# Last batch's query/key projection and attention scores rewritten as three-term split float32r matmuls, with the operand splitting spread over VectorE and GpSimd and the scratch buffers shared

A Trainium2 kernel in raw Bass, reviewed for correctness before it was run.

## The reference

~~~python
import numpy as np
import jax
import jax.numpy as jnp
def _softmax(x, axis=-1):
    return jax.nn.softmax(x, axis=axis)
def _gelu(x):
    return jax.nn.gelu(x, approximate=True)
def _silu(x):
    return jax.nn.silu(x)
def _sigmoid(x):
    return jax.nn.sigmoid(x)
def _layernorm(x, axis=-1, eps=1e-05):
    m = jnp.mean(x, axis=axis, keepdims=True)
    v = jnp.var(x, axis=axis, keepdims=True)
    return (x - m) / jnp.sqrt(v + eps)
def _scatter_add(tgt, idx, src, axis=0):
    return tgt.at[idx].add(src)
def _segment_sum(src, seg, n):
    return jax.ops.segment_sum(src, seg, n)
kernel_name = 'mk_xattn_ffn_d1_seqx_r4_86066b'
def setup_inputs(seed: int=0):
    np.random.seed(seed)
    _w = jnp.asarray
    def _rec_inputs():
        import jax
        import jax.numpy as jnp
        _rk = jax.random.key(seed)
        x = 7.22e-05 + 1 * jax.random.normal(jax.random.fold_in(_rk, 1), (4, 512, 512), jnp.float32)
        _lenS = 512 - jax.random.randint(jax.random.fold_in(_rk, 7), (4,), 0, max(1, 512 // 4) + 1, jnp.int32)
        _lenS2 = 512 - jax.random.randint(jax.random.fold_in(_rk, 8), (4,), 0, max(1, 512 // 4) + 1, jnp.int32)
        _ctx_1024P = jax.random.normal(jax.random.fold_in(_rk, 11), (4, 16, 256), jnp.float32)
        _ctx_1024c = jax.random.dirichlet(jax.random.fold_in(_rk, 511), 0.3 * jnp.ones((16,), jnp.float32), (4, 512))
        _ctx_1024t = jnp.einsum('bsk,bkd->bsd', _ctx_1024c, _ctx_1024P)
        _ctx_1024t = _ctx_1024t * jax.lax.rsqrt(jnp.mean(jnp.square(_ctx_1024t)) + 1e-12) * 0.953939
        ctx_1024 = 2.81802e-05 + 1.00001 * (_ctx_1024t + 0.3 * jax.random.normal(jax.random.fold_in(_rk, 611), (4, 512, 256), jnp.float32))
        return (x, ctx_1024)
    x, ctx_1024 = _rec_inputs()
    def _L0_xattn_setup():
        import jax, jax.numpy as jnp
        import numpy as np
        key = jax.random.key(seed)
        ks = jax.random.split(key, 6)
        B, L, N, C, D = (8, 128, 512, 256, 128)
        return {'teacher_logits': jax.random.normal(ks[0], (B, L, N), dtype=jnp.float32), 'teacher_features': jax.random.normal(ks[1], (B, N, C), dtype=jnp.float32), 'Wq': jax.random.normal(ks[2], (D, C), dtype=jnp.float32) * (1.0 / np.sqrt(C)), 'bq': jnp.zeros((D,), dtype=jnp.float32), 'Wk': jax.random.normal(ks[3], (D, C), dtype=jnp.float32) * (1.0 / np.sqrt(C)), 'bk': jnp.zeros((D,), dtype=jnp.float32)}
    _L0_xattn_all = _L0_xattn_setup()
    _L0_xattn_in = {k: v for k, v in _L0_xattn_all.items() if k in ('Wq', 'bq', 'Wk', 'bk')}
    del _L0_xattn_all
    def _L0_ffn_setup():
        import jax, jax.numpy as jnp
        import numpy as np
        EPS = 1e-08
        def _bit_quant(w):
            scale = jnp.maximum(jnp.mean(jnp.abs(w)), EPS)
            w_ternary = jnp.clip(jnp.round(w / scale), -1.0, 1.0)
            return w + jax.lax.stop_gradient(w_ternary - w)
        key = jax.random.key(seed)
        k = jax.random.split(key, 5)
        emb, dff = (512, 2048)
        B, S = (4, 512)
        x = jax.random.normal(k[0], (B, S, emb), dtype=jnp.float32)
        w1 = jax.random.normal(k[1], (dff, emb), dtype=jnp.float32) * 0.02
        b1 = jax.random.normal(k[2], (dff,), dtype=jnp.float32) * 0.02
        w2 = jax.random.normal(k[3], (emb, dff), dtype=jnp.float32) * 0.02
        b2 = jax.random.normal(k[4], (emb,), dtype=jnp.float32) * 0.02
        return {'x': x, 'w1': w1, 'b1': b1, 'w2': w2, 'b2': b2}
    _L0_ffn_all = _L0_ffn_setup()
    _L0_ffn_in = {k: v for k, v in _L0_ffn_all.items() if k in ('w1', 'b1', 'w2', 'b2')}
    del _L0_ffn_all
    return {'x': x, 'ctx_1024': ctx_1024, 'L0_xattn_Wq': _L0_xattn_in['Wq'], 'L0_xattn_bq': _L0_xattn_in['bq'], 'L0_xattn_Wk': _L0_xattn_in['Wk'], 'L0_xattn_bk': _L0_xattn_in['bk'], 'L0_ffn_w1': _L0_ffn_in['w1'], 'L0_ffn_b1': _L0_ffn_in['b1'], 'L0_ffn_w2': _L0_ffn_in['w2'], 'L0_ffn_b2': _L0_ffn_in['b2']}
def reference(x, ctx_1024, L0_xattn_Wq, L0_xattn_bq, L0_xattn_Wk, L0_xattn_bk, L0_ffn_w1, L0_ffn_b1, L0_ffn_w2, L0_ffn_b2):
    import jax
    import jax.numpy as jnp
    def _L0_xattn_ref(teacher_logits, teacher_features, Wq, bq, Wk, bk):
        import jax, jax.numpy as jnp
        import numpy as np
        query = jnp.einsum('bnc,dc->bnd', teacher_features, Wq) + bq
        key = jnp.einsum('bnc,dc->bnd', teacher_features, Wk) + bk
        energy = jnp.einsum('bnd,bmd->bnm', query, key)
        attention = jax.nn.softmax(energy, axis=-1)
        x_m = jnp.einsum('bln,bmn->blm', teacher_logits, attention)
        return x_m
    def _L0_ffn_ref(x, w1, b1, w2, b2):
        import jax, jax.numpy as jnp
        import numpy as np
        EPS = 1e-08
        def _bit_quant(w):
            scale = jnp.maximum(jnp.mean(jnp.abs(w)), EPS)
            w_ternary = jnp.clip(jnp.round(w / scale), -1.0, 1.0)
            return w + jax.lax.stop_gradient(w_ternary - w)
        w1q = _bit_quant(w1)
        w2q = _bit_quant(w2)
        h = jnp.einsum('bsd,fd->bsf', x, w1q) + b1
        h = jax.nn.gelu(h, approximate=False)
        return jnp.einsum('bsf,df->bsd', h, w2q) + b2
    x = x + _L0_xattn_ref(_layernorm(x, axis=-1), ctx_1024, L0_xattn_Wq, L0_xattn_bq, L0_xattn_Wk, L0_xattn_bk)
    x = x + _L0_ffn_ref(_layernorm(x, axis=-1), L0_ffn_w1, L0_ffn_b1, L0_ffn_w2, L0_ffn_b2)
    return x
_drawn_inputs = setup_inputs
def setup_inputs(seed=0):
    import zlib
    import numpy as np
    out = dict(_drawn_inputs(seed))
    spreads = {'L0_xattn_bq': (0.0, 0.1), 'L0_xattn_bk': (0.0, 2.0)}
    factors = {'L0_ffn_b1': 57.884, 'L0_ffn_b2': 64.0}
    for name, (base, spread) in spreads.items():
        noise = np.random.default_rng([zlib.crc32(name.encode()), seed]).standard_normal(out[name].shape)
        drawn = base * np.exp(spread * noise) if base else spread * noise
        out[name] = jnp.asarray(drawn.astype(out[name].dtype))
    for name, factor in factors.items():
        out[name] = (out[name] * factor).astype(out[name].dtype)
    return out
~~~

## The kernel before

This version passed the check below.

Parts that the change does not touch are left out, as marked.

~~~python
from contextlib import ExitStack
import concourse.bass as bass
from concourse import mybir
from concourse.alu_op_type import AluOpType as ALU
ACT = mybir.ActivationFunctionType
AX = mybir.AxisListType
F32 = mybir.dt.float32
F16 = mybir.dt.float16
U8 = mybir.dt.uint8
I32 = mybir.dt.int32
LN_SCALE = 2.0 ** 10
PROB_SCALE = 2.0 ** 15
HIDDEN_TOP = 2.0 ** 14
LN_EPS = 1e-5
QUANT_EPS = 1e-8
WARM_UP = 10
ROUND = 1.5 * 2.0 ** 23
def xattn_ffn(nc, x, ctx_in, Wq, bq, Wk, bk, w1, b1, w2, b2, out):
    B, L, D = x.shape
    C = ctx_in.shape[2]
    H = Wq.shape[0]
    F = w1.shape[0]
    P = 128
    NT = L // P
    NC = C // P
    ND = D // P
    NF = F // P
    Q = 4
    R = P // Q
    NCH = 8
    WN = F * D // P
    CH = WN // NCH
    GROUPS = NF // 4
    EARLY = 2
    LAST = B - 1
    B1, W1, W2 = 0, 1, 2
    assert ctx_in.shape[1] == L and D == L and H == P and D == ND * P and B == 4
    with ExitStack() as stack:
        def sb(name, shape, dt=F32):
            return stack.enter_context(nc.sbuf_tensor(name, shape, dt))
        def sem(name):
            return stack.enter_context(nc.semaphore(name))
# ... lines 43 to 45 left out
        w1T = sb("w1T", [P, NF, ND, P], F16)
        x2T = sb("x2T", [P, 2, 2, 2, ND, L // 2], F16)
        gT_hi = sb("gT_hi", [P, NF, L], F16)
        gT_lo = sb("gT_lo", [P, NF, L], F16)
        xn = sb("xn", [P, NT, D])
        probs = sb("probs", [P, NT, D])
        x2n = sb("x2n", [P, NT, D])
        W_raw = x2n[:, 0:2, 0:C]
        W_columns = W_raw.rearrange("p s (i k) -> p s k i", k=NC)
        ctx_sb = sb("ctx_sb", [P, L // R, C // Q])
        ctx0_rows = ctx_sb[:].rearrange("p a b -> p (a b)").rearrange("p (t c) -> p t c", t=NT)
        ctx0_columns = ctx0_rows.rearrange("p t (i k) -> p t k i", k=NC)
        ctxT = sb("ctxT", [P, NC, L])
        qkT = sb("qkT", [P, 2, L])
        WT = sb("WT", [P, 2, NC, H])
        abs_out = sb("abs_out", [P, CH], U8)
        b2_sb = sb("b2_sb", [P, D])
        ident = sb("ident", [P, P])
        ones = sb("ones", [P, P])
        b1_rows = ones[0:NF]
        b1_col = sb("b1_col", [P, NF])
        b1_abs = sb("b1_abs", [P, NF])
        bqk = sb("bqk", [P, 2])
        bound = sb("bound", [P, 1])
        h_scale = sb("h_scale", [P, 1])
        h_unscale = sb("h_unscale", [P, 1])
        abs_sum = sb("abs_sum", [P, 2, NCH])
        abs_row = sb("abs_row", [P, 3])
        scale = sb("scale", [P, 2])
        inv_scale = sb("inv_scale", [P, 2])
        stats = sb("stats", [P, NT, 6])
# ... lines 77 to 92 left out
        ST = 2 * NT * D
# ... lines 94 to 97 left out
        N_TERNARY = 4
        def x2_stage(b):
            return lo_stage[:, 0] if b == 0 else w1_stage[:, b % 2]
        def xn_stage(b):
            return w2_stage[:, 0]
        def probs_stage(b):
            return w2_stage[:, 1]
        def stage_tile(stage, v, t):
            return stage[:, v].rearrange("p (j t m) -> p t j m", j=ND, t=NT)[:, t]
        def x2_stage_tile(b, v, t):
            return x2_stage(b)[:, v].rearrange("p (h j t m) -> p h t j m", h=2, j=ND, t=NT // 2)[:, t // 2, t % 2]
        def by_blocks(tile):
            return tile.rearrange("p (j m) -> p j m", j=ND)
        turned = [w1T[:].rearrange("p k j f -> p (k j f)"), gT_hi[:].rearrange("p k t -> p (k t)"),
                  w2_flat.bitcast(F16)[:, 2 * ST:4 * ST]]
        def turned_half(b, n):
            return turned[min(b, EARLY)][:, n * ST:(n + 1) * ST].rearrange("p (v j t) -> p v j t", v=2, j=ND)
        def xnT(b):
            return turned_half(b, 0)
        def probsT(b):
            return turned_half(b, 1)
        ps_t = [stack.enter_context(nc.psum_tensor(f"ps_t{i}", [P, L], F32)) for i in range(4)]
        ps_e = [stack.enter_context(nc.psum_tensor(f"ps_e{i}", [P, L], F32)) for i in range(4)]
        W_here, b1_here, bqk_here, ctx_here = sem("W_here"), sem("b1_here"), sem("bqk_here"), sem("ctx_here")
        ctx0_here = [sem(f"ctx0_here{h}") for h in range(2)]
        x_here = [sem(f"x_here{b}") for b in range(B)]
        w_here = [[sem(f"w{m + 1}_here{h}") for h in range(2)] for m in range(2)]
        b2_here, out_done = sem("b2_here"), sem("out_done")
        w1T_here = [sem(f"w1T_here{c}") for c in range(NCH)]
        w2T_here = [sem(f"w2T_here{c}") for c in range(NCH)]
        x2T_here = [sem(f"x2T_here{b}") for b in range(B)]
        xnT_here = [sem(f"xnT_here{b}") for b in range(EARLY, B)]
        probsT_here = [sem(f"probsT_here{b}") for b in range(EARLY, B)]
        ident_zero, ident_done = sem("ident_zero"), sem("ident_done")
        rstd_done, xn_done = sem("rstd_done"), sem("xn_done")
        rstd2_done, x2n_done = sem("rstd2_done"), sem("x2n_done")
        scaled, rounded = sem("scaled"), sem("rounded")
        probs_done, b2_added = sem("probs_done"), sem("b2_added")
        WT_ready, b1T_ready, total_ready = sem("WT_ready"), sem("b1T_ready"), sem("total_ready")
        ctx0T_ready = sem("ctx0T_ready")
        qk_ready, scores_ready = sem("qk_ready"), sem("scores_ready")
        xnT_ready, probsT_ready, attn_ready = sem("xnT_ready"), sem("probsT_ready"), sem("attn_ready")
        hidden_ready, y_ready = sem("hidden_ready"), sem("y_ready")
        WT_done, qkT_done, exp_done, abs_done = sem("WT_done"), sem("qkT_done"), sem("exp_done"), sem("abs_done")
        probsT_hi_done, xnT_hi_done = sem("probsT_hi_done"), sem("xnT_hi_done")
        x2_hi_done, xn_hi_done, probs_hi_done = sem("x2_hi_done"), sem("xn_hi_done"), sem("probs_hi_done")
        gelu_done, gT_hi_done = sem("gelu_done"), sem("gT_hi_done")
        zeros_done, ones_done = sem("zeros_done"), sem("ones_done")
        ln_step, ln2_step, minus_half_done = sem("ln_step"), sem("ln2_step"), sem("minus_half_done")
        xn0_read = sem("xn0_read")
        ctx0T_done = sem("ctx0T_done")
        ctxT_ready, b1_col_done, b1_abs_done = sem("ctxT_ready"), sem("b1_col_done"), sem("b1_abs_done")
        stats_done, mv_done = sem("stats_done"), sem("mv_done")
        stats2_done, mv2_done = sem("stats2_done"), sem("mv2_done")
        max_done, inv_done, x2_done, y_done = sem("max_done"), sem("inv_done"), sem("x2_done"), sem("y_done")
        b1_total_read = sem("b1_total_read")
        abs_row_done, total_read, inv_scale_done = sem("abs_row_done"), sem("total_read"), sem("inv_scale_done")
        tern_done = sem("tern_done")
        bound_step, h_scale_done = sem("bound_step"), sem("h_scale_done")
        x2_lo_done, xn_lo_done, probs_lo_done = sem("x2_lo_done"), sem("xn_lo_done"), sem("probs_lo_done")
        bank_read = [sem(f"bank_read{j}") for j in range(4)]
        N_PROBS0, N_XN1, N_PROBS1 = 0, 1, 2
        def n_hidden(b, g):
            return 3 + GROUPS * b + g
        def xn_bank(b, j):
            return ps_e[j] if b == 0 else ps_t[j]
        def qk_bank(b, s):
            if b == 0:
                return ps_t[2 + s]
            return ps_t[s] if b <= EARLY else ps_e[s]
        def scores_bank(b, t):
            return ps_e[t] if b <= EARLY else ps_e[t % 2]
        def chunk_source(m, c):
# ... lines 171 to 178 left out
        HALVES = (slice(0, D // 2), slice(D // 2, D))
        LAST_BANKS = (ps_e[3], ps_e[0])
# ... lines 181 to 192 left out
        def _(sp):
            def load_ctx0():
                rows = ctx_in[0].rearrange("(t p) c -> p t c", p=P)
                for h in range(2):
                    sp.dma_start(ctx0_rows[:, 2 * h:2 * h + 2], rows[:, 2 * h:2 * h + 2]).then_inc(ctx0_here[h], 16)
            def load_ctx(b):
                sp.wait_ge(ctxT_ready, b)
                for q in range(Q):
                    sp.dma_start(ctx_sb[q * R:(q + 1) * R], ctx_view[b, q]).then_inc(ctx_here, 16)
            def load_x(b):
                sp.dma_start(x_sb[:, b], x_tiles[b]).then_inc(x_here[b], 16)
            def load_w(m, h):
                n = raws[m].shape[1] // 4
                for i in (2 * h, 2 * h + 1):
                    sp.dma_start(raws[m][:, i * n:(i + 1) * n, :], w_views[m][:, i * n:(i + 1) * n, :]).then_inc(w_here[m][h], 16)
            def turn(dst, stage, v, here):
                sp.dma_start_transpose(dst[:, v].rearrange("p j (t k) -> p (j t) k", t=NT), stage[:, v]).then_inc(here, 16)
            def turn_x2(b):
                if b >= 2:
                    sp.wait_ge(hidden_ready, NF * (b - 1))
                for v, done in enumerate((x2_hi_done, x2_lo_done)):
                    sp.wait_ge(done, NT * (b + 1))
                    sp.dma_start_transpose(x2T[:, b % 2, v].rearrange("p h j (t k) -> p (h j t) k", k=P),
                                           x2_stage(b)[:, v]).then_inc(x2T_here[b], 16)
            def turn_first_x2(h):
                for v, done in enumerate((x2_hi_done, x2_lo_done)):
                    sp.wait_ge(done, NT // 2 * (h + 1))
                    sp.dma_start_transpose(x2T[:, 0, v, h].rearrange("p j (t k) -> p (j t) k", k=P),
                                           x2_stage(0)[:, v, h * NT * D // 2:(h + 1) * NT * D // 2]).then_inc(x2T_here[0], 16)
            def turn_xn(b):
                if b > EARLY:
                    sp.wait_ge(attn_ready, NT * b)
                sp.wait_ge(xn_hi_done, NT * (b - EARLY + 1))
                turn(xnT(b), xn_stage(b), 0, xnT_here[b - EARLY])
                sp.wait_ge(xn_lo_done, NT * (b - EARLY + 1))
                turn(xnT(b), xn_stage(b), 1, xnT_here[b - EARLY])
            def turn_probs(b):
                sp.wait_ge(probs_hi_done, NT * (b - EARLY + 1))
                turn(probsT(b), probs_stage(b), 0, probsT_here[b - EARLY])
                sp.wait_ge(probs_lo_done, NT * (b - EARLY + 1))
                turn(probsT(b), probs_stage(b), 1, probsT_here[b - EARLY])
            def turn_w1(c):
                sp.wait_ge(tern_done, c + 1)
                sp.dma_start_transpose(w1T[:, 2 * c:2 * c + 2].rearrange("p k j f -> p (k j) f"),
                                       chunk_whole(0, c)).then_inc(w1T_here[c], 16)
            def turn_w2(c):
                if c == 0:
                    for n in range(NCH // 2):
                        sp.wait_ge(w1T_here[n], 16)
                sp.wait_ge(tern_done, NCH + c + 1)
                sp.dma_start_transpose(w2T[:, 2 * c:2 * c + 2].rearrange("p k (j e) -> p (k j) e", j=ND),
                                       w2_ternary[:, c % N_TERNARY]).then_inc(w2T_here[c], 16)
            def store(b, tiles=range(NT)):
                for t in tiles:
                    sp.wait_ge(y_done, NT * b + t + 1)
                    sp.dma_start(out_tiles[b, :, t], x_sb[:, b, t]).then_inc(out_done, 16)
            load_ctx0()
            sp.dma_start(bqk[:, 0:1], bq.rearrange("(p a) -> p a", a=1)).then_inc(bqk_here, 16)
            sp.dma_start(bqk[:, 1:2], bk.rearrange("(p a) -> p a", a=1)).then_inc(bqk_here, 16)
            load_x(0)
            load_ctx(1)
# ... lines 254 to 258 left out
            load_ctx(2)
            sp.dma_start(b2_sb[:], b2.rearrange("(a d) -> a d", a=1).to_broadcast([P, D])).then_inc(b2_here, 16)
            load_x(2)
            load_x(3)
# ... lines 263 to 281 left out
            for n, columns in enumerate(HALVES):
                sp.wait_ge(y_done, NT * B + n)
                sp.dma_start(out_tiles[LAST, :, NT - 1, columns], x_sb[:, LAST, NT - 1, columns]).then_inc(out_done, 16)
            sp.wait_ge(out_done, 16 * (B * NT + 1))
        @block.gpsimd
        def _(pool):
            def inverse_std(c, ve, r, step, n, done):
                pool.wait_ge(step, 2 * n + 2)
                nc.gpsimd.tensor_tensor(r[:, c], ve[:, c], minus_half[:, c], ALU.pow).then_inc(done, 1)
                pool.wait_ge(done, n + 1)
            def layernorm(b):
                inverse_std(slice(0, NT), var_eps, rstd, ln_step, b, rstd_done)
                if 0 < b <= EARLY:
                    pool.wait_ge(xnT_ready, ND * b)
                elif b > EARLY:
                    pool.wait_ge(xn_hi_done, NT * (b - EARLY))
                    pool.wait_ge(xn_lo_done, NT * (b - EARLY))
                for t in range(NT):
                    nc.gpsimd.tensor_scalar(xn[:, t], x_sb[:, b, t], neg_mean[:, t:t + 1], rstd[:, t:t + 1],
                                            ALU.add, ALU.mult).then_inc(xn_done, 1)
            def layernorm2(b, tiles=range(NT), step=None):
                inverse_std(slice(tiles[0], tiles[-1] + 1), var_eps2, rstd2, ln2_step, b + 1 if step is None else step,
                            rstd2_done)
                if b:
                    pool.wait_ge(x2_hi_done, NT * b)
                    pool.wait_ge(x2_lo_done, NT * b)
                else:
                    pool.wait_ge(WT_ready, 1)
                for t in tiles:
                    nc.gpsimd.tensor_scalar(x2n[:, t], x_sb[:, b, t], neg_mean2[:, t:t + 1], rstd2[:, t:t + 1],
                                            ALU.add, ALU.mult).then_inc(x2n_done, 1)
            def normalise_probs(b):
                for t in range(NT):
                    pool.wait_ge(inv_done, NT * b + t + 1)
                    nc.gpsimd.tensor_scalar(probs[:, t], probs[:, t], row_inv[:, t:t + 1], PROB_SCALE,
                                            ALU.mult, ALU.mult).then_inc(probs_done, 1)
            def add_b2(b):
                if b == 0:
                    pool.wait_ge(b2_here, 16)
                for t in range(NT):
                    pool.wait_ge(x2n_done, NT * b + t + 1)
                    nc.gpsimd.tensor_tensor(x_sb[:, b, t], x_sb[:, b, t], b2_sb[:], ALU.add).then_inc(b2_added, 1)
            def round_weights(m):
                pool.wait_ge(inv_scale_done, m + 1)
                for c in range(NCH):
                    src = chunk_source(m, c)
                    nc.gpsimd.tensor_scalar(src, src, inv_scale[:, m:m + 1], ROUND, ALU.mult,
                                            ALU.add).then_inc(scaled, 1)
                    pool.wait_ge(scaled, NCH * m + c + 1)
                    nc.gpsimd.tensor_scalar(chunk_whole(m, c), src, -ROUND, 1.0, ALU.add,
                                            ALU.mult).then_inc(rounded, 1)
            nc.gpsimd.memset(ident[:], 0.0).then_inc(ident_zero, 1)
            pool.wait_ge(ident_zero, 1)
            nc.gpsimd.affine_select(out=ident[:], in_=ident[:], compare_op=ALU.not_equal, fill=1.0, base=0,
                                    pattern=[[-1, P]], channel_multiplier=1).then_inc(ident_done, 1)
            pool.wait_ge(minus_half_done, 1)
            layernorm(0)
            normalise_probs(0)
            layernorm(1)
            normalise_probs(1)
            layernorm2(0, range(0, 2), 0)
            layernorm2(0, range(2, NT), 1)
            round_weights(0)
            round_weights(1)
            add_b2(0)
            layernorm2(1)
            layernorm(2)
            normalise_probs(2)
            add_b2(1)
            layernorm2(2)
            layernorm(3)
            normalise_probs(3)
            add_b2(2)
            layernorm2(3)
            add_b2(3)
        @block.tensor
        def _(pe):
            def first_projection():
                for h in range(2):
                    pe.wait_ge(ctx0_here[h], 16)
                    for k in range(NC):
                        for t in (2 * h, 2 * h + 1):
                            mm = nc.tensor.transpose(ps_t[k][:, t * P:(t + 1) * P], ctx0_columns[:, t, k], ident[:])
                        if h == 1:
                            mm.then_inc(ctx0T_ready, 1)
                pe.wait_ge(WT_done, 1)
                pe.wait_ge(ctx0T_done, 1)
                for s in (1, 0):
                    nc.tensor.matmul(qk_bank(0, s)[:], WT[:, s, 0], ctxT[:, 0], start=True, stop=False)
                pe.wait_ge(ctxT_ready, 1)
                for s in (1, 0):
                    nc.tensor.matmul(qk_bank(0, s)[:], WT[:, s, 1], ctxT[:, 1], start=False,
                                     stop=True).then_inc(qk_ready, 1)
            def project(b, free):
                pe.wait_ge(ctxT_ready, b + 1)
                for s in range(2):
                    free(s)
                    for k in range(NC):
                        mm = nc.tensor.matmul(qk_bank(b, s)[:], WT[:, s, k], ctxT[:, k], start=(k == 0),
                                              stop=(k == NC - 1))
                    mm.then_inc(qk_ready, 1)
            def scores(b, tiles, free):
                pe.wait_ge(qkT_done, 2 * b + 3 if b else 2)
                for t in tiles:
                    free(t)
                    nc.tensor.matmul(scores_bank(b, t)[:], qkT[:, 0, t * P:(t + 1) * P], qkT[:, 1], start=True,
                                     stop=True).then_inc(scores_ready, 1)
            def turn_xn(b):
                pe.wait_ge(xn_done, NT * b + NT)
                for j in range(ND):
                    if b:
                        pe.wait_ge(bank_read[j], N_XN1)
                    else:
                        pe.wait_ge(exp_done, j + 1)
                    for t in range(NT):
                        mm = nc.tensor.transpose(xn_bank(b, j)[:, t * P:(t + 1) * P], xn[:, t, j * P:(j + 1) * P], ident[:])
                    mm.then_inc(xnT_ready, 1)
            def turn_probs(b):
                pe.wait_ge(probs_done, NT * b + NT)
                for j in range(NT):
                    if b:
                        pe.wait_ge(bank_read[j], N_PROBS1)
                    elif j < 2:
                        pe.wait_ge(qkT_done, 3 + j + 1)
                    elif j == 2:
                        pe.wait_ge(b1_col_done, 1)
                    for t in range(NT):
                        mm = nc.tensor.transpose(ps_t[j][:, t * P:(t + 1) * P], probs[:, t, j * P:(j + 1) * P], ident[:])
                    mm.then_inc(probsT_ready, 1)
            def total(m, bank):
                pe.wait_ge(ones_done, 1)
                pe.wait_ge(abs_row_done, m + 1)
                nc.tensor.matmul(bank[:, 0:1], ones[:], abs_row[:, m:m + 1], start=True, stop=True).then_inc(total_ready, 1)
            def attend(b, free, tiles):
                for t in tiles:
                    free(t)
                    for n, (u, v) in enumerate(((0, 0), (1, 0), (0, 1))):
                        for j in range(NT):
# ... lines 420 to 433 left out
                            mm = nc.tensor.matmul(attn_bank(b, t)[:], xnT(b)[:, u, j, t * P:(t + 1) * P],
                                                  probsT(b)[:, v, j], start=(n == 0 and j == 0),
                                                  stop=(n == 2 and j == NT - 1))
                    mm.then_inc(attn_ready, 1)
            def hidden(b, g):
                if g == 0:
# ... lines 440 to 488 left out
            for s in range(2):
                for k in range(NC):
                    mm = nc.tensor.transpose(ps_e[2][:, (2 * s + k) * P:(2 * s + k + 1) * P],
                                             W_columns[:, s, k], ident[:])
            mm.then_inc(WT_ready, 1)
            first_projection()
            def free(t):
                if t == 1:
                    pe.wait_ge(qkT_done, 3)
            scores(0, range(NT), free)
            project(1, lambda k: None)
            pe.wait_ge(b1_here, 16)
            nc.tensor.transpose(ps_t[2][:, 0:NF], b1_rows[:], ident[0:NF, 0:NF]).then_inc(b1T_ready, 1)
            turn_xn(0)
            turn_probs(0)
            scores(1, range(NT), lambda t: pe.wait_ge(xn0_read, t + 1))
            turn_xn(1)
            attend(0, lambda t: pe.wait_ge(exp_done, NT + t + 1), [0, 1])
            turn_probs(1)
            attend(0, lambda t: pe.wait_ge(exp_done, NT + t + 1), [2, 3])
            attend(1, lambda t: pe.wait_ge(x2_done, t + 1), [0])
            pe.wait_ge(bank_read[2], N_PROBS1 + 1)
            total(B1, ps_t[2])
            pe.wait_ge(bank_read[3], N_PROBS1 + 1)
            total(W1, ps_t[3])
            attend(1, lambda t: pe.wait_ge(x2_done, t + 1), [1, 2])
            project(2, lambda s: pe.wait_ge(bank_read[s], N_PROBS1 + 1))
            attend(1, lambda t: pe.wait_ge(x2_done, t + 1), [3])
            pe.wait_ge(total_read, W1)
            total(W2, ps_t[3])
            scores(2, range(NT), lambda t: pe.wait_ge(x2_done, NT + t + 1))
            def scores_free(b):
                def free(t):
                    if t >= 2:
                        pe.wait_ge(exp_done, NT * b + t - 1)
                return free
            def attend_free(b):
                def free(t):
                    if b == EARLY and t < 2:
                        pe.wait_ge(y_done, t + 1)
                    elif t < 2:
                        pe.wait_ge(exp_done, NT * b + t + 3)
                    else:
                        pe.wait_ge(x2_done, NT * b + t - 1)
                return free
            for g in range(GROUPS):
                hidden(0, g)
            first_output()
            for b in (1, 2):
                a = b + 1
                hidden(b, 0)
                attend(a, attend_free(a), [0])
                hidden(b, 1)
                attend(a, attend_free(a), [1])
                hidden(b, 2)
                attend(a, attend_free(a), [2, 3])
                hidden(b, 3)
                if b == 1:
                    project(3, lambda s: pe.wait_ge(x2_done, NT * 2 + s + 3))
                    output(b, 0)
                    scores(3, (0, 1), scores_free(3))
                    output(b, 1)
                    scores(3, (2, 3), scores_free(3))
                    output(b, 2)
                    output(b, 3)
                else:
                    for t in range(NT):
                        output(b, t)
            for g in range(GROUPS):
                hidden(LAST, g)
            for t in range(NT - 1):
                output(LAST, t)
            for half, columns in enumerate(HALVES):
                if half == 0:
                    pe.wait_ge(y_done, NT * LAST + 2)
                else:
                    pe.wait_ge(x2_done, NT * B)
                last_output(half, columns)
        @block.scalar
        def _(act):
            def copy_first_qk():
                for s, columns, n in ((1, slice(0, L), 1), (0, slice(0, P), 2), (0, slice(P, L), 2)):
                    act.wait_ge(qk_ready, n)
                    nc.scalar.activation(qkT[:, s, columns], qk_bank(0, s)[:, columns], ACT.Identity,
                                         bias=bqk[:, s:s + 1]).then_inc(qkT_done, 1)
            def copy_qk(b):
                for s in range(2):
                    act.wait_ge(qk_ready, 2 * b + s + 1)
                    nc.scalar.activation(qkT[:, s], qk_bank(b, s)[:], ACT.Identity,
                                         bias=bqk[:, s:s + 1]).then_inc(qkT_done, 1)
            def exps(b, tiles=range(NT)):
                for t in tiles:
                    act.wait_ge(max_done, NT * b + t + 1)
# ... lines 582 to 587 left out
            def high_turned_xn(b):
                for j in range(ND):
                    act.wait_ge(xnT_ready, ND * b + j + 1)
                    nc.scalar.copy(xnT(b)[:, 0, j], xn_bank(b, j)[:]).then_inc(xnT_hi_done, 1)
            def high_x2(b, tiles=range(NT)):
                if b == 1:
                    act.wait_ge(w1T_here[6], 16)
# ... lines 595 to 681 left out
        def _(dve):
            def copy_turned_ctx0():
                for k, done in enumerate((ctx0T_done, ctxT_ready)):
                    dve.wait_ge(ctx0T_ready, k + 1)
                    nc.vector.tensor_copy(ctxT[:, k], ps_t[k][:]).then_inc(done, 1)
            def turn_ctx(b):
                dve.wait_ge(ctx_here, 16 * Q * b)
                dve.wait_ge(qk_ready, 2 * b)
                nc.vector.transpose(ctxT[:].rearrange("p k (tb r) -> p tb k r", r=R),
                                    ctx_sb[:].rearrange("p tb (c k) -> p tb k c", c=R)).then_inc(ctxT_ready, 1)
            def low_turned_probs(b, tiles=range(NT)):
                for j in tiles:
                    dve.wait_ge(probsT_hi_done, NT * b + j + 1)
                    nc.vector.tensor_tensor(probsT(b)[:, 1, j], ps_t[j][:], probsT(b)[:, 0, j],
                                            ALU.subtract).then_inc(bank_read[j], 1)
            def low_turned_xn(b):
                for j in range(ND):
                    dve.wait_ge(xnT_hi_done, ND * b + j + 1)
                    nc.vector.tensor_tensor(xnT(b)[:, 1, j], xn_bank(b, j)[:], xnT(b)[:, 0, j],
                                            ALU.subtract).then_inc(bank_read[j] if b else xn0_read, 1)
            def low_x2(b, tiles=range(NT)):
                if b == 3:
                    dve.wait_ge(x2T_here[1], 32)
                for t in tiles:
                    dve.wait_ge(x2_hi_done, NT * b + t + 1)
                    nc.vector.tensor_tensor(x2_stage_tile(b, 1, t), by_blocks(x2n[:, t]),
                                            x2_stage_tile(b, 0, t), ALU.subtract).then_inc(x2_lo_done, 1)
            def low_xn(b):
                if b > EARLY:
                    dve.wait_ge(xnT_here[0], 32)
                    dve.wait_ge(probsT_here[0], 32)
                for t in range(NT):
                    dve.wait_ge(xn_hi_done, NT * (b - EARLY) + t + 1)
                    nc.vector.tensor_tensor(stage_tile(xn_stage(b), 1, t), by_blocks(xn[:, t]),
                                            stage_tile(xn_stage(b), 0, t), ALU.subtract).then_inc(xn_lo_done, 1)
            def low_probs(b):
                for t in range(NT):
                    dve.wait_ge(probs_hi_done, NT * (b - EARLY) + t + 1)
                    nc.vector.tensor_tensor(stage_tile(probs_stage(b), 1, t), by_blocks(probs[:, t]),
                                            stage_tile(probs_stage(b), 0, t), ALU.subtract).then_inc(probs_lo_done, 1)
            def maximum(b, t):
                dve.wait_ge(scores_ready, NT * b + t + 1)
                nc.vector.tensor_reduce(row_max[:, t:t + 1], scores_bank(b, t)[:], AX.X, ALU.max,
                                        negate=True).then_inc(max_done, 1)
            def inverse(b, t):
                dve.wait_ge(exp_done, NT * b + t + 1)
                nc.vector.reciprocal(row_inv[:, t:t + 1], row_sum[:, t:t + 1]).then_inc(inv_done, 1)
            def scaled_moments(c, mv_t, ve, nm, step):
                nc.vector.tensor_scalar(ve[:, c], mv_t[:, c, 1], LN_EPS, LN_SCALE ** -2, ALU.add, ALU.mult).then_inc(step, 1)
                nc.vector.tensor_scalar(nm[:, c], mv_t[:, c, 0], -1.0, None, ALU.mult).then_inc(step, 1)
            def moments(b):
                dve.wait_ge(x_here[b], 16)
                for t in range(NT):
                    nc.vector.bn_stats(stats[:, t], x_sb[:, b, t]).then_inc(stats_done, 1)
                for t in range(NT):
                    dve.wait_ge(stats_done, NT * b + t + 1)
# ... lines 738 to 742 left out
            def residual(b, t):
                dve.wait_ge(attn_ready, NT * b + t + 1)
                nc.vector.scalar_tensor_tensor(out=x_sb[:, b, t], in0=attn_bank(b, t)[:],
                                               scalar=1.0 / (LN_SCALE * PROB_SCALE), in1=x_sb[:, b, t],
                                               op0=ALU.mult, op1=ALU.add).then_inc(x2_done, 1)
            def moments2(b, t):
                dve.wait_ge(x2_done, NT * b + t + 1)
                nc.vector.bn_stats(stats2[:, t], x_sb[:, b, t]).then_inc(stats2_done, 1)
            def aggregate2(b, tiles=range(NT)):
                for t in tiles:
                    dve.wait_ge(stats2_done, NT * b + t + 1)
# ... lines 754 to 762 left out
            def quantiser_scale(m, bank):
                dve.wait_ge(total_ready, m + 1)
                nc.vector.tensor_scalar(scale[:, m - 1:m], bank[:, 0:1], 1.0 / (F * D), QUANT_EPS,
                                        ALU.mult, ALU.max).then_inc(total_read, 1)
                dve.wait_ge(total_read, m)
                nc.vector.reciprocal(inv_scale[:, m - 1:m], scale[:, m - 1:m]).then_inc(inv_scale_done, 1)
            def b1_columns():
# ... lines 770 to 773 left out
                nc.vector.tensor_scalar(b1_abs[:].bitcast(I32), b1_col[:].bitcast(I32), 0x7FFFFFFF, None,
                                        ALU.bitwise_and).then_inc(b1_abs_done, 1)
                dve.wait_ge(b1_abs_done, 1)
                nc.vector.tensor_reduce(abs_row[:, B1:B1 + 1], b1_abs[:], AX.X, ALU.add).then_inc(abs_row_done, 1)
# ... lines 778 to 900 left out
            low_probs(2)
            for t in range(NT):
                result(0, t)
            low_gelus(1, range(0, 4))
            residual(2, 0)
            moments2(2, 0)
            moments(3)
            low_gelus(1, range(4, 8))
            residual(2, 1)
            moments2(2, 1)
            low_gelus(1, range(8, 12))
            residual(2, 2)
            moments2(2, 2)
            residual(2, 3)
            moments2(2, 3)
            aggregate2(2)
            low_gelus(1, range(12, 16))
            result(1, 0)
            maximum(3, 0)
            maximum(3, 1)
            low_x2(2)
            inverse(3, 0)
            inverse(3, 1)
            low_xn(3)
            result(1, 1)
            maximum(3, 2)
            maximum(3, 3)
            inverse(3, 2)
            inverse(3, 3)
            result(1, 2)
            low_probs(3)
            result(1, 3)
            low_gelus(2, range(0, 4))
# ... lines 934 to 950 left out
            for t in range(NT - 1):
                result(LAST, t)
            for n, columns in enumerate(HALVES):
                dve.wait_ge(y_ready, NT * B + n)
                dve.wait_ge(b2_added, NT * B)
                nc.vector.scalar_tensor_tensor(out=x_sb[:, LAST, NT - 1, columns],
                                               in0=LAST_BANKS[n][:, columns], scalar=h_unscale[:, 0:1],
                                               in1=x_sb[:, LAST, NT - 1, columns],
                                               op0=ALU.mult, op1=ALU.add).then_inc(y_done, 1)
_INS = ["x", "ctx_1024", "L0_xattn_Wq", "L0_xattn_bq", "L0_xattn_Wk", "L0_xattn_bk",
        "L0_ffn_w1", "L0_ffn_b1", "L0_ffn_w2", "L0_ffn_b2"]
def kernel(**inputs):
    import numpy as np
    import concourse.bacc as bacc
    from concourse.bass_utils import run_bass_kernel_spmd
    nc = bacc.Bacc("TRN2", target_bir_lowering=False, num_devices=1)
    arrays, args = {}, []
    for name in _INS:
        a = np.ascontiguousarray(inputs[name])
        arrays[f"in_{name}"] = a
        args.append(nc.dram_tensor(f"in_{name}", a.shape, mybir.dt.from_np(a.dtype), kind="ExternalInput").ap())
    shape = arrays["in_x"].shape
    out = nc.dram_tensor("out", shape, F32, kind="ExternalOutput").ap()
    xattn_ffn(nc, *args, out)
    r = run_bass_kernel_spmd(nc, [arrays], core_ids=[0])
    return r.results[0]["out"]
~~~

## The change

For the last batch, the fp32 projection and score matmuls become float32r matmuls on operands split into an upper part (the top 20 bits of the word) and an exact remainder, summing upper·upper, upper·lower and lower·upper. VectorE cuts the words with a bit mask, GpSimd and VectorE write the float32r parts, and TensorE accumulates the three terms in one PSUM group. The cut copies live in the part of `w2_flat` that holds `xnT` between batches 2 and 3. One `parts` buffer serves first the context and then the query/key, and a smaller DMA scratch pays for the new SBUF.

~~~diff
--- before.py
+++ after.py
@@ -5,8 +5,9 @@
 ACT = mybir.ActivationFunctionType
 AX = mybir.AxisListType
 F32 = mybir.dt.float32
 F16 = mybir.dt.float16
+F32R = mybir.dt.float32r
 U8 = mybir.dt.uint8
 I32 = mybir.dt.int32
 LN_SCALE = 2.0 ** 10
 PROB_SCALE = 2.0 ** 15
@@ -14,8 +15,9 @@
 LN_EPS = 1e-5
 QUANT_EPS = 1e-8
 WARM_UP = 10
 ROUND = 1.5 * 2.0 ** 23
+UPPER_BITS = -(1 << 12)
 def xattn_ffn(nc, x, ctx_in, Wq, bq, Wk, bk, w1, b1, w2, b2, out):
     B, L, D = x.shape
     C = ctx_in.shape[2]
     H = Wq.shape[0]
@@ -57,8 +59,10 @@
         ctx0_columns = ctx0_rows.rearrange("p t (i k) -> p t k i", k=NC)
         ctxT = sb("ctxT", [P, NC, L])
         qkT = sb("qkT", [P, 2, L])
         WT = sb("WT", [P, 2, NC, H])
+        W_parts = sb("W_parts", [P, 2, 2, NC, H], F32R)
+        parts = sb("parts", [P, 2, NC * L], F32R)
         abs_out = sb("abs_out", [P, CH], U8)
         b2_sb = sb("b2_sb", [P, D])
         ident = sb("ident", [P, P])
         ones = sb("ones", [P, P])
@@ -109,8 +113,13 @@
         def by_blocks(tile):
             return tile.rearrange("p (j m) -> p j m", j=ND)
         turned = [w1T[:].rearrange("p k j f -> p (k j f)"), gT_hi[:].rearrange("p k t -> p (k t)"),
                   w2_flat.bitcast(F16)[:, 2 * ST:4 * ST]]
+        ctx_parts = parts[:].rearrange("p v (k l) -> p v k l", k=NC)
+        qk_parts = parts[:].rearrange("p v (s l) -> p v s l", s=2)
+        ctx_cut = w2_flat[:, ST:ST + NC * L]
+        W_cut = w2_flat[:, ST + NC * L:ST + NC * L + 2 * NC * H]
+        qk_cut = w2_flat[:, ST:ST + 2 * L]
         def turned_half(b, n):
             return turned[min(b, EARLY)][:, n * ST:(n + 1) * ST].rearrange("p (v j t) -> p v j t", v=2, j=ND)
         def xnT(b):
             return turned_half(b, 0)
@@ -130,8 +139,9 @@
         probsT_here = [sem(f"probsT_here{b}") for b in range(EARLY, B)]
         ident_zero, ident_done = sem("ident_zero"), sem("ident_done")
         rstd_done, xn_done = sem("rstd_done"), sem("xn_done")
         rstd2_done, x2n_done = sem("rstd2_done"), sem("x2n_done")
+        W_parts_done, ctx_parts_done, qk_upper_done = sem("W_parts_done"), sem("ctx_parts_done"), sem("qk_upper_done")
         scaled, rounded = sem("scaled"), sem("rounded")
         probs_done, b2_added = sem("probs_done"), sem("b2_added")
         WT_ready, b1T_ready, total_ready = sem("WT_ready"), sem("b1T_ready"), sem("total_ready")
         ctx0T_ready = sem("ctx0T_ready")
@@ -144,8 +154,10 @@
         gelu_done, gT_hi_done = sem("gelu_done"), sem("gT_hi_done")
         zeros_done, ones_done = sem("zeros_done"), sem("ones_done")
         ln_step, ln2_step, minus_half_done = sem("ln_step"), sem("ln2_step"), sem("minus_half_done")
         xn0_read = sem("xn0_read")
+        W_cut_done, ctx_cut_done, qk_cut_done = sem("W_cut_done"), sem("ctx_cut_done"), sem("qk_cut_done")
+        qk_lower_done = sem("qk_lower_done")
         ctx0T_done = sem("ctx0T_done")
         ctxT_ready, b1_col_done, b1_abs_done = sem("ctxT_ready"), sem("b1_col_done"), sem("b1_abs_done")
         stats_done, mv_done = sem("stats_done"), sem("mv_done")
         stats2_done, mv2_done = sem("stats2_done"), sem("mv2_done")
@@ -221,8 +233,11 @@
                                            x2_stage(0)[:, v, h * NT * D // 2:(h + 1) * NT * D // 2]).then_inc(x2T_here[0], 16)
             def turn_xn(b):
                 if b > EARLY:
                     sp.wait_ge(attn_ready, NT * b)
+                    sp.wait_ge(qk_ready, 2 * B)
+                    sp.wait_ge(qk_upper_done, 1)
+                    sp.wait_ge(qk_lower_done, 1)
                 sp.wait_ge(xn_hi_done, NT * (b - EARLY + 1))
                 turn(xnT(b), xn_stage(b), 0, xnT_here[b - EARLY])
                 sp.wait_ge(xn_lo_done, NT * (b - EARLY + 1))
                 turn(xnT(b), xn_stage(b), 1, xnT_here[b - EARLY])
@@ -329,8 +344,24 @@
                                             ALU.add).then_inc(scaled, 1)
                     pool.wait_ge(scaled, NCH * m + c + 1)
                     nc.gpsimd.tensor_scalar(chunk_whole(m, c), src, -ROUND, 1.0, ALU.add,
                                             ALU.mult).then_inc(rounded, 1)
+            def split_W():
+                pool.wait_ge(W_cut_done, 1)
+                flat = W_parts[:].rearrange("p v s k h -> p v (s k h)")
+                nc.gpsimd.tensor_scalar(flat[:, 0], W_cut, 1.0, None, ALU.mult).then_inc(W_parts_done, 1)
+                nc.gpsimd.tensor_tensor(flat[:, 1], WT[:].rearrange("p s k h -> p (s k h)"), W_cut,
+                                        ALU.subtract).then_inc(W_parts_done, 1)
+            def split_ctx():
+                pool.wait_ge(ctx_cut_done, 1)
+                flat = ctx_parts.rearrange("p v k l -> p v (k l)")
+                nc.gpsimd.tensor_scalar(flat[:, 0], ctx_cut, 1.0, None, ALU.mult).then_inc(ctx_parts_done, 1)
+                nc.gpsimd.tensor_tensor(flat[:, 1], ctxT[:].rearrange("p k l -> p (k l)"), ctx_cut,
+                                        ALU.subtract).then_inc(ctx_parts_done, 1)
+            def upper_qk():
+                pool.wait_ge(qk_cut_done, 1)
+                nc.gpsimd.tensor_scalar(qk_parts[:, 0].rearrange("p s l -> p (s l)"), qk_cut, 1.0, None,
+                                        ALU.mult).then_inc(qk_upper_done, 1)
             nc.gpsimd.memset(ident[:], 0.0).then_inc(ident_zero, 1)
             pool.wait_ge(ident_zero, 1)
             nc.gpsimd.affine_select(out=ident[:], in_=ident[:], compare_op=ALU.not_equal, fill=1.0, base=0,
                                     pattern=[[-1, P]], channel_multiplier=1).then_inc(ident_done, 1)
@@ -347,9 +378,12 @@
             layernorm2(1)
             layernorm(2)
             normalise_probs(2)
             add_b2(1)
+            split_W()
+            split_ctx()
             layernorm2(2)
+            upper_qk()
             layernorm(3)
             normalise_probs(3)
             add_b2(2)
             layernorm2(3)
@@ -379,8 +413,28 @@
                     for k in range(NC):
                         mm = nc.tensor.matmul(qk_bank(b, s)[:], WT[:, s, k], ctxT[:, k], start=(k == 0),
                                               stop=(k == NC - 1))
                     mm.then_inc(qk_ready, 1)
+            PARTS = ((0, 0), (0, 1), (1, 0))
+            def project_by_parts(free):
+                pe.wait_ge(W_parts_done, 2)
+                pe.wait_ge(ctx_parts_done, 2)
+                for s in range(2):
+                    free(s)
+                    for n, (u, v) in enumerate(PARTS):
+                        for k in range(NC):
+                            mm = nc.tensor.matmul(qk_bank(LAST, s)[:], W_parts[:, u, s, k], ctx_parts[:, v, k],
+                                                  start=(n == 0 and k == 0), stop=(n == 2 and k == NC - 1))
+                    mm.then_inc(qk_ready, 1)
+            def scores_by_parts(tiles, free):
+                pe.wait_ge(qk_upper_done, 1)
+                pe.wait_ge(qk_lower_done, 1)
+                for t in tiles:
+                    free(t)
+                    for n, (u, v) in enumerate(PARTS):
+                        mm = nc.tensor.matmul(scores_bank(LAST, t)[:], qk_parts[:, u, 0, t * P:(t + 1) * P],
+                                              qk_parts[:, v, 1], start=(n == 0), stop=(n == 2))
+                    mm.then_inc(scores_ready, 1)
             def scores(b, tiles, free):
                 pe.wait_ge(qkT_done, 2 * b + 3 if b else 2)
                 for t in tiles:
                     free(t)
@@ -543,13 +597,13 @@
                 hidden(b, 2)
                 attend(a, attend_free(a), [2, 3])
                 hidden(b, 3)
                 if b == 1:
-                    project(3, lambda s: pe.wait_ge(x2_done, NT * 2 + s + 3))
+                    project_by_parts(lambda s: pe.wait_ge(x2_done, NT * 2 + s + 3))
                     output(b, 0)
-                    scores(3, (0, 1), scores_free(3))
+                    scores_by_parts((0, 1), scores_free(3))
                     output(b, 1)
-                    scores(3, (2, 3), scores_free(3))
+                    scores_by_parts((2, 3), scores_free(3))
                     output(b, 2)
                     output(b, 3)
                 else:
                     for t in range(NT):
@@ -718,8 +772,21 @@
                 for t in range(NT):
                     dve.wait_ge(probs_hi_done, NT * (b - EARLY) + t + 1)
                     nc.vector.tensor_tensor(stage_tile(probs_stage(b), 1, t), by_blocks(probs[:, t]),
                                             stage_tile(probs_stage(b), 0, t), ALU.subtract).then_inc(probs_lo_done, 1)
+            def cut(out_t, in_t, done):
+                nc.vector.tensor_scalar(out_t.bitcast(I32), in_t.bitcast(I32), UPPER_BITS, None,
+                                        ALU.bitwise_and).then_inc(done, 1)
+            def cut_projection():
+                cut(W_cut, WT[:].rearrange("p s k h -> p (s k h)"), W_cut_done)
+                cut(ctx_cut, ctxT[:].rearrange("p k l -> p (k l)"), ctx_cut_done)
+            def split_qk():
+                dve.wait_ge(qkT_done, 2 * B)
+                flat = qkT[:].rearrange("p s l -> p (s l)")
+                cut(qk_cut, flat, qk_cut_done)
+                dve.wait_ge(qk_cut_done, 1)
+                nc.vector.tensor_tensor(qk_parts[:, 1].rearrange("p s l -> p (s l)"), flat, qk_cut,
+                                        ALU.subtract).then_inc(qk_lower_done, 1)
             def maximum(b, t):
                 dve.wait_ge(scores_ready, NT * b + t + 1)
                 nc.vector.tensor_reduce(row_max[:, t:t + 1], scores_bank(b, t)[:], AX.X, ALU.max,
                                         negate=True).then_inc(max_done, 1)
@@ -912,10 +979,12 @@
             residual(2, 2)
             moments2(2, 2)
             residual(2, 3)
             moments2(2, 3)
+            cut_projection()
             aggregate2(2)
             low_gelus(1, range(12, 16))
+            split_qk()
             result(1, 0)
             maximum(3, 0)
             maximum(3, 1)
             low_x2(2)
@@ -962,9 +1031,9 @@
 def kernel(**inputs):
     import numpy as np
     import concourse.bacc as bacc
     from concourse.bass_utils import run_bass_kernel_spmd
-    nc = bacc.Bacc("TRN2", target_bir_lowering=False, num_devices=1)
+    nc = bacc.Bacc("TRN2", target_bir_lowering=False, num_devices=1, dynamic_dma_scratch_size=4096)
     arrays, args = {}, []
     for name in _INS:
         a = np.ascontiguousarray(inputs[name])
         arrays[f"in_{name}"] = a
~~~

## The check

The check is the build for the chip, then a run in the instruction-level simulator with its race detector on. The run must end, and the outputs must be finite and agree with the reference within bounds. The ways it can end:

A. it passes
B. a data race: two accesses to the same memory (SBUF, PSUM or DRAM) that nothing orders, a PSUM bank conflict among them
C. a semaphore race: a wait that different increments can meet, or an increment or clear that is not ordered with a wait and can change what the wait sees
D. deadlock or hang: instructions wait on each other for ever, whether the build finds the cycle, the simulator stops, or the run times out
E. NaN or inf turns up in an output or on the way
F. wrong values: finite, but they differ from the reference by more than the check allows
G. a read of memory that was never written or still holds another tile's data, or an access out of bounds
H. the build refuses the kernel: no space, an operand or instruction that the hardware rules do not allow, or a check of the builder such as low-precision accumulation
I. the chip stops the program with an error

## The review, before the run

**Space and operand rules.** `W_parts` takes 2·2·2·128·4 = 4096 bytes per partition and `parts` takes 2·1024·4 = 8192. The sum, 12288, is exactly what a 16 KiB scratch gives back at `dynamic_dma_scratch_size=4096`. Every visible DMA is issued from SP. The float32r tiles are written by arithmetic instructions with a float32r output, not by a bitcast. The matmul shapes, 128×128 by 128×512, fit one bank.

**Numerics.** The mask −4096 leaves 11 stored mantissa bits, and the remainder is exact with at most 12 significant bits. Only lower·lower is dropped, about 2^-24 relative. This looks safe.

**Scratch over `xnT`.** `turned[2]` is floats 4096 to 8191 of `w2_flat`, and `xnT` is the first 2048 of them. `ctx_cut`, `W_cut` and `qk_cut` all lie inside.
- `cut_projection()` follows `residual(2, 3)`, which waits for `attn_ready` 12, so `attend(2)` has finished reading `xnT(2)`.
- SP's `turn_xn(3)` waits for `qk_ready` 8, `qk_upper_done` and `qk_lower_done`. These cover every reader of the cuts.
- `qk_cut` overwrites `ctx_cut` only after Pool has read it, through `ctx_parts_done`, the projection and ACT's copy.

**Sources of the first cuts.** `WT` is ordered through PE's `WT_done` wait and later PE-to-DVE waits. `ctxT` for batch 3 is written by DVE's own `turn_ctx`. Nothing shown waits for `ctxT_ready` 4 any more, but DVE queue order and intervening DVE waits on later DVE increments, such as `x2_done`, cover it.

**Deadlock.** Pool's `split_W` and `split_ctx` need only DVE's cuts, and DVE needs nothing from Pool past `add_b2(1)` to reach them. `upper_qk` follows `layernorm2(2)`, whose `aggregate2(2)` comes before `split_qk`. SP's added waits precede `low_xn(3)`, which the second transpose already needed. No cycle appears.

**Query/key handoff, the place that deserves the least trust.** `split_qk` begins with `dve.wait_ge(qkT_done, 2 * B)`, which is 8. The increments of `qkT_done` are:
- `copy_first_qk` loops over three pieces and gives 3.
- `copy_qk(1)` brings it to 5 and `copy_qk(2)` to 7.
- `copy_qk(3)` with s=0 brings it to 8, and with s=1 to 9.

The replaced `scores(3)` waited for `2 * b + 3` = 9. At 8 only `qkT[:, 0]` of batch 3 is there. ACT may still be waiting for `qk_ready` 8, or may be writing `qkT[:, 1]`.

Three pairs of accesses lose their order:
- DVE's cut and subtract read all 1024 columns of `flat`, so they read `qkT[:, 1]` while ACT writes it.
- `qk_parts` and `ctx_parts` are views of the same `parts`. The eighth `qkT_done` implies only `qk_ready` 7, so PE's s=1 projection may still read `ctx_parts` while Pool and DVE overwrite it.
- `scores_by_parts` waits only for `qk_upper_done` and `qk_lower_done`. Its t=1 matmul writes `ps_e[1]`, which is `qk_bank(3, 1)`, with nothing saying that ACT's s=1 read has ended. `scores_free(3)` does not wait for t<2.

The preceding DVE work, `low_gelus(1, range(12, 16))`, waits on ACT. It would close the gap only if ACT ran `copy_qk(3)` before those gelus. PE issues `hidden(1, 3)` before the projection, and the projection now also waits for four Pool instructions, so the gelus naturally come first. DVE then arrives about when ACT goes from s=0 to s=1, so the overlap is also likely in time. Waiting for `2 * B + 1` would close all three.

The count is met by one engine's increments in a fixed order, so this is a memory race and not a semaphore race. `qkT[:, 1]` holds finite batch 2 data, so NaN is unlikely.

Chances: A 4%, B 86%, C 1%, D 1%, E 0.5%, F 3%, G 0.5%, H 3.5%, I 0.5%.

Forecast: B

## The result

The version failed with a data race.

~~~text
RaceCondition: Single-core race (core 0)
WRITE(qkT) without proper synchronization with prior op READ(qkT) which is DVE instruction #216, but this WRITE is only synchronized with DVE instructions through #205.
Prior Instruction I-2947 : DVE TensorScalarPtr wait:S[qkT_done]>=8 out=[dt.int32@w2_raw_set+4096:[[8192, 128], [1, 1024]]] in=[dt.int32@qkT_set:[[1024, 128], [1, 1024]], -4096] op0=AluOpType.bitwise_and reverse0=False op1=AluOpType.bypass reverse1=False apply_transpose=False is_tensor_scalar_addr=False is_scalar_tensor_tensor=False is_tensor_tensor_scan=False negate_second_output=False  update:S[qk_cut_done]++1
Current Instruction I-2343 : ACT Activation wait:S[qk_ready]>=8 out=[dt.float32@qkT_set+512:[[1024, 128], [1, 512]]] in=[dt.float32@ps_e1_set:[[512, 128], [1, 512]], dt.float32@bqk_set+1:[[2, 128], [1, 1]], 1, 0] func=ActivationFunctionType.Identity  update:S[qkT_done]++1
~~~

## The repair

A later version passed the same check. Against the failing version:

~~~diff
--- before.py
+++ after.py
@@ -774,19 +774,19 @@
                     nc.vector.tensor_tensor(stage_tile(probs_stage(b), 1, t), by_blocks(probs[:, t]),
                                             stage_tile(probs_stage(b), 0, t), ALU.subtract).then_inc(probs_lo_done, 1)
             def cut(out_t, in_t, done):
                 nc.vector.tensor_scalar(out_t.bitcast(I32), in_t.bitcast(I32), UPPER_BITS, None,
                                         ALU.bitwise_and).then_inc(done, 1)
             def cut_projection():
                 cut(W_cut, WT[:].rearrange("p s k h -> p (s k h)"), W_cut_done)
                 cut(ctx_cut, ctxT[:].rearrange("p k l -> p (k l)"), ctx_cut_done)
             def split_qk():
-                dve.wait_ge(qkT_done, 2 * B)
+                dve.wait_ge(qkT_done, 2 * B + 1)
                 flat = qkT[:].rearrange("p s l -> p (s l)")
                 cut(qk_cut, flat, qk_cut_done)
                 dve.wait_ge(qk_cut_done, 1)
                 nc.vector.tensor_tensor(qk_parts[:, 1].rearrange("p s l -> p (s l)"), flat, qk_cut,
                                         ALU.subtract).then_inc(qk_lower_done, 1)
             def maximum(b, t):
                 dve.wait_ge(scores_ready, NT * b + t + 1)
                 nc.vector.tensor_reduce(row_max[:, t:t + 1], scores_bank(b, t)[:], AX.X, ALU.max,
                                         negate=True).then_inc(max_done, 1)
~~~

## Why

**The fault.** `split_qk` starts with `dve.wait_ge(qkT_done, 2 * B)`. With B = 4 this is a wait for 8. The formula suits two increments per batch, but the first batch makes three.

The count goes as follows:
- `copy_first_qk` loops over `((1, slice(0, L), 1), (0, slice(0, P), 2), (0, slice(P, L), 2))`, one `qkT_done` each: 3.
- Each later `copy_qk(b)` adds two. Batch 1 ends at 5, batch 2 at 7 and batch 3 at 9.

The calls of `copy_qk` are in lines left out. The older wait in `scores`, `2 * b + 3 if b else 2`, gives the same totals, 5, 7 and 9. The eighth increment is therefore the s = 0 copy of batch 3, and the s = 1 copy of `qkT[:, 1]` may not have begun.

`split_qk` nevertheless reads all of `qkT`, through `flat = qkT[:].rearrange("p s l -> p (s l)")`, 1024 columns.

**The message.** The prior instruction is the cut: it waits for `S[qkT_done]>=8`, reads `qkT_set:[[1024, 128], [1, 1024]]`, applies `-4096` with `bitwise_and`, and increments `qk_cut_done`. The current one is an ACT activation that waits for `S[qk_ready]>=8`, reads `ps_e1_set` with the bias at `bqk_set+1`, and writes `qkT_set+512`, 512 columns.

`qk_ready` rises by two per batch, so 8 is the last projection of batch 3. `ps_e[1]` is `qk_bank(3, 1)`. This is `copy_qk(3)` at s = 1.

The DVE read was DVE instruction #216. ACT's waits order it after DVE only through #205, and DVE's wait for 8 does not put the read behind this write. Read and write overlap in columns 512 to 1023 with no order either way. The message names the read as the prior operation, so in that run the cut came before the write it needed.

**The repair.** The only changed line is `dve.wait_ge(qkT_done, 2 * B + 1)`. Nine is reached only when both ACT copies of batch 3 are complete, so cut and subtract read finished data. This cures the fault: it restores the producer-to-consumer order and does not hide the access. The other lines of that diff are context.

Two further pairs follow from the same short wait, by reading; the failing run stopped at the first.
- `qk_parts` and `ctx_parts` are views of `parts`. At count 8 only `qk_ready` 7 is implied, so PE's s = 1 projection could still read `ctx_parts` while it is overwritten. The ninth copy waits for `qk_ready` 8, after that projection's last matmul.
- `scores_by_parts` writes `ps_e[1]` at t = 1, the bank that ACT reads for s = 1. Its waits on `qk_upper_done` and `qk_lower_done` follow the cut, so they now follow ACT's read too.

The repaired version passed, which fits both being closed by the same line.

**Not settled.** The message does not show which values the cut or the subtract took, or whether the output would have left its bounds. Whether the checker would have reported the two further pairs was not run.

## On a chip

Yes: by the Trainium skill's architecture overview, engines order themselves only through semaphores and unsynchronised access to one memory is a real hazard, so VectorE could cut batch 2's keys, or a mix of two batches, and give wrong scores with no error. By reading, PE could also write `ps_e[1]` while ACT reads it, which the skill's PSUM page describes as a collision that corrupts data and ends the run with an error status. None of this was run on a chip.

## The review in hindsight

The review was right in cause and letter. The deciding step was to count `qkT_done` by its increments and not to trust `2 * B`: three from `copy_first_qk`, then two per batch, so "with s=0 brings it to 8, and with s=1 to 9". Comparing this with the wait of the replaced `scores(3)`, `2 * b + 3`, confirmed that the new wait was one short.

It also asked whether some other wait would order the pair by accident. It followed `low_gelus(1, range(12, 16))` to ACT and judged that those gelus come before `copy_qk(3)`. That ordering, and the view that "the overlap is also likely in time", were inferred from PE's order and the added Pool work, since the ACT calls are in lines left out, so they were an estimate. The message fits it: the read was reported as prior to the s = 1 write.

The fix it proposed, `2 * B + 1`, is the one that passed.

## What to carry to other kernels

When new code waits on an existing semaphore, add up the increments from the first trip on; a special first batch with an extra piece shifts every later target. Compare the new target with the wait it replaces: here the old consumer waited for 9 and the new one for 8. Check also that the target covers every column the consumer reads, since a wait one short can leave exactly the last half unordered.
